# A change to a kernel

A Trainium2 kernel in raw Bass. Each change is traced through the code before it is run; then its result is given, and at the end why.

## The inputs

The reference program's inputs, by name, type and shape:

~~~text
L0_attn_x: float32 [4, 512, 512]
L0_attn_wq: float32 [2048, 512]
L0_attn_wk: float32 [512, 512]
L0_attn_wv: float32 [512, 512]
L0_attn_wo: float32 [512, 2048]
L0_attn_q_norm_w: float32 [2048]
L0_attn_k_norm_w: float32 [512]
L0_ffn_gate_w: float32 [1408, 512]
L0_ffn_up_w: float32 [1408, 512]
L0_ffn_down_w: float32 [512, 1408]
L0_ffn_gate_s: float32 [1408]
L0_ffn_up_s: float32 [1408]
L0_ffn_down_s: float32 [512]
~~~

## The kernel

This version passes the check below. Parts that the changes do not touch are left out, as marked.

~~~python
from contextlib import ExitStack
import concourse.bass as bass
import numpy as np
from concourse import mybir
F32 = mybir.dt.float32
F32R = mybir.dt.float32r
F16 = mybir.dt.float16
ACT = mybir.ActivationFunctionType
ALU = mybir.AluOpType
P = 128
B, T, D = 4, 512, 512
H, G, HD = 32, 8, 64
REP = H // G
WINDOW = 256
INTER = 1408
KC = D // P
TT = T // P
QC, KVC = H * HD // P, G * HD // P
WQKV = (H + 2 * G) * HD
NB = WINDOW // P + 1
WIN = NB * P
IC = INTER // P
RMS_EPS, LN_EPS = 1e-6, 1e-5
BIG = 1e30
VSCALE = 1024.0
NGEMM = QC + KVC + TT
NSQ = QC + KVC - 2
WBLOCKS = WQKV // T
UNITS = 2 * TT * REP
LAG = TT + 1
STEP = 6
START = 2
RING = 4
PIECE = 3
DMA = 16
RATIO = 2.0 ** (-8.0 / H)
TINY = 1e-30
CONSTANTS = 6
def projection_schedule():
    k0, q = QC, iter(range(QC))
    order = [("gemm", n) for n in range(k0 + 2)] + [("root", 0)]
    for n, count in zip(range(k0 + 2, NGEMM), (3, 3, 3, 3, 2, 2)):
        order += [("norm", next(q)) for _ in range(count)] + [("gemm", n)]
        if n == k0 + KVC + 1:
            order.append(("root", 1))
    return order + [("norm", f) for f in range(QC, QC + KVC)]
def feed_forward_pieces():
    return [(kind, c, min(PIECE, IC - c)) for c in range(0, IC, PIECE) for kind in ("gate", "up", "down")]
SCHEDULE = projection_schedule()
PIECES = feed_forward_pieces()
def attention_loops(eng, attend):
    attend(0)
    with eng.Fori(1, LAG) as n:
# ... lines 54 to 61 left out
def at_least(eng, sem, value):
    if isinstance(value, int) and value <= 0:
        return
    eng.wait_ge(sem, value)
def part_products(a_hi, a_lo, b_hi, b_lo):
    return ((a_hi, b_hi), (a_lo, b_hi), (a_hi, b_lo))
def window(i):
    first = max(0, i - NB + 1)
    return first, i - first + 1, (first - i + NB - 1) * P
def qk_stores(b, f):
    per_q, per_k = 2 * DMA, 4 * DMA
    in_batch = per_q * (f // 2) if f < QC else per_q * (QC // 2) + per_k * ((f - QC) // 2)
    return (per_q * (QC // 2) + per_k * (KVC // 2)) * b + in_batch
def sandwich_layer(nc, x, wqT, wkT, wvT, woT, q_norm, k_norm, gateT, upT, downT, gate_s, up_s, down_s, out):
    x_t = x.rearrange("b (i p) d -> b p i d", p=P)
    out_t = out.rearrange("b (i p) d -> b p i d", p=P)
    x_flat = x.rearrange("b (i p) d -> (b i) p d", p=P)
    q_scr = nc.dram_tensor("q_scr", [B * H, HD, 2, T], F32, kind="Internal").ap()
    k_scr = nc.dram_tensor("k_scr", [B * G, HD, 2, 2, T], F32, kind="Internal").ap()
    v_scr = nc.dram_tensor("v_scr", [B * G, P, TT, 2 * HD], F16, kind="Internal").ap()
    o_scr = nc.dram_tensor("o_scr", [B * TT, TT, P, 2 * REP * HD], F32, kind="Internal").ap()
    vn_scr = nc.dram_tensor("vn_scr", [P, G * HD], F32, kind="Internal").ap()
    z_scr = nc.dram_tensor("z_scr", [B * TT, P, D], F32, kind="Internal").ap()
    with ExitStack() as ctx:
        def sb(scope, name, shape, dt=F32):
            return scope.enter_context(nc.sbuf_tensor(name, shape, dt))
        def sem(name):
            return ctx.enter_context(nc.semaphore(name))
        def sems(names):
            return [sem(name) for name in names.split()]
        bank = [ctx.enter_context(nc.psum_tensor(f"bank{i}", [P, 512], F32)) for i in range(8)]
# ... lines 93 to 99 left out
        eps_rms = sb(ctx, "eps_rms", [P, 1])
        eps_tiny = sb(ctx, "eps_tiny", [P, 1])
        warm = sb(ctx, "warm", [P, 1])
        with ExitStack() as s1:
            w_hi = sb(s1, "w_hi", [P, KC, WQKV], F32R)
            w_lo = sb(s1, "w_lo", [P, KC, WQKV], F32R)
            w_stage = sb(s1, "w_stage", [P, 2, KC, T])
            xT_hi = sb(s1, "xT_hi", [P, KC, T], F32R)
            xT_lo = sb(s1, "xT_lo", [P, KC, T], F32R)
            x_in = sb(s1, "x_in", [P, TT, D])
            raw = sb(s1, "raw", [P, QC + KVC, T])
            square = sb(s1, "square", [P, 2, T])
            sum_sq = sb(s1, "sum_sq", [P, 2, T])
            inv_rms = sb(s1, "inv_rms", [P, 2, T])
            qk_hi = sb(s1, "qk_hi", [P, 2, T], F32R)
            qk_lo = sb(s1, "qk_lo", [P, 2, T], F32R)
            v_out = sb(s1, "v_out", [P, G, 2, HD], F16)
            qn_raw = sb(s1, "qn_raw", [P, QC])
            norm_w = sb(s1, "norm_w", [P, QC + KVC])
        with ExitStack() as s2:
            wo_hi = sb(s2, "wo_hi", [P, QC, D], F32R)
            wo_lo = sb(s2, "wo_lo", [P, QC, D], F32R)
            wo_stage = sb(s2, "wo_stage", [P, 2, D])
            q_st = sb(s2, "q_st", [P, 2, REP, T], F32R)
            k_st = sb(s2, "k_st", [P, 2, 2, T], F32R)
            v_st = sb(s2, "v_st", [P, 2, TT, 2 * HD], F16)
            dist = sb(s2, "dist", [P, WIN])
            slopes = sb(s2, "slopes", [P, H + 4 * REP])
            v_norm = sb(s2, "v_norm", [P, G + 2, HD])
            bias = sb(s2, "bias", [P, 2, REP, WIN])
            u_sb = sb(s2, "u_sb", [P, RING, WIN])
            low = sb(s2, "low", [P, RING])
            p_sb = sb(s2, "p_sb", [P, RING, WIN])
# ... lines 133 to 143 left out
            x_res = sb(s2, "x_res", [P, D])
            y_n = sb(s2, "y_n", [P, D])
            z_out = sb(s2, "z_out", [P, D])
        with ExitStack() as s4:
            gu_hi = sb(s4, "gu_hi", [P, KC, 2, INTER], F32R)
            gu_lo = sb(s4, "gu_lo", [P, KC, 2, INTER], F32R)
            dn_hi = sb(s4, "dn_hi", [P, IC, D], F32R)
# ... lines 151 to 164 left out
        const_ready, x_loaded, norm_loaded, norm_ready, vn_stored = sems(
            "const_ready x_loaded norm_loaded norm_ready vn_stored")
# ... lines 167 to 169 left out
        ln_stats, ln_moments, ln_var, ln_rstd, ln_done = sems("ln_stats ln_moments ln_var ln_rstd ln_done")
        xT_psum, xT_hi_ready, xT_ready, gemm_done = sems("xT_psum xT_hi_ready xT_ready gemm_done")
        raw_ready, sq_ready, acc_ready, ssq_psum, root_ready, inv_ready = sems(
            "raw_ready sq_ready acc_ready ssq_psum root_ready inv_ready")
        scaled, qk_hi_ready, qk_ready, v_hi_ready, v_ready, v_stored = sems(
            "scaled qk_hi_ready qk_ready v_hi_ready v_ready v_stored")
        qk_stored = sems("qk_stored0 qk_stored1")
        held = sem("held")
        heads_loaded, o_stored, wo_loaded = sems("heads_loaded0 heads_loaded1"), sems("o_stored0 o_stored1"), sems("wo_loaded0 wo_loaded1")
        dist_ready, bias_ready, vn_loaded = sems("dist_ready bias_ready vn_loaded")
        s_psum, u_ready, p_ready, pT_psum, pT_hi_ready, pT_ready, pv_done = sems(
            "s_psum u_ready p_ready pT_psum pT_hi_ready pT_ready pv_done")
        inv_sum_ready, o_low_ready, o_raw_ready, o_mid_ready, o_ready = sems(
            "inv_sum_ready o_low_ready o_raw_ready o_mid_ready o_ready")
        wo_hi_ready, wo_ready, tile_loaded, res1_loaded, oT_psum, oT_hi_ready, oT_ready, oT_used = sems(
            "wo_hi_ready wo_ready tile_loaded res1_loaded oT_psum oT_hi_ready oT_ready oT_used")
# ... lines 186 to 203 left out
        def hold(eng):
            eng.sem_inc(held, 1)
        @block.sync
        def _(sp):
# ... lines 208 to 217 left out
            def project(b, last=False):
                if not last:
                    sp.wait_ge(xT_psum, KC * b + KC)
                    sp.dma_start(x_in[:], x_t[bass.ds(b + 1, 1)].rearrange("a p i d -> p (a i) d")).then_inc(x_loaded, DMA)
                for kind, n in SCHEDULE:
                    if kind == "gemm" and n == QC and isinstance(b, int) and b == 0:
                        sp.wait_ge(v_norm_ready, 1)
                        sp.dma_start(vn_scr, raw[:, QC + KVC - 1]).then_inc(vn_stored, DMA)
                    if kind == "gemm" and n >= QC + KVC:
                        i = n - QC - KVC
                        sp.wait_ge(v_ready, TT * b + i + 1)
                        sp.dma_start(v_scr[bass.ds(b * G, G), :, i].rearrange("g p n -> p g n"),
                                     v_out[:].rearrange("p g t d -> p g (t d)")).then_inc(v_stored, DMA)
                    if kind == "norm":
                        sp.wait_ge(qk_ready, (QC + KVC) * b + n + 1)
                        for part, tile in enumerate((qk_hi, qk_lo)):
                            src = tile[:, n % 2].bitcast(F32)
                            if n < QC:
                                sp.dma_start(q_scr[bass.ds(b * H + 2 * n, 2), :, part].rearrange("h d n -> (h d) n"), src).then_inc(qk_stored[n % 2], DMA)
                            else:
                                for copy in range(2):
                                    sp.dma_start(k_scr[bass.ds(b * G + 2 * (n - QC), 2), :, copy, part].rearrange("h d n -> (h d) n"), src).then_inc(qk_stored[n % 2], DMA)
            project(0)
            with sp.Fori(1, B - 1) as b:
                project(b)
            project(B - 1, last=True)
            def stage1_stored(eng):
                for s in range(2):
                    eng.wait_ge(qk_stored[s], qk_stores(B, 0))
                eng.wait_ge(v_stored, DMA * B * TT)
                eng.wait_ge(vn_stored, DMA)
            stage1_stored(sp)
            def load_heads(n, s):
                at_least(sp, pv_done, UNITS * (n - 1) + UNITS // 2 * (s + 1))
                g = 2 * n + s
                sp.dma_start(k_st[:, s].bitcast(F32),
                             k_scr[bass.ds(g, 1)].rearrange("a d c t n -> (a d c) t n")).then_inc(heads_loaded[s], DMA)
                sp.dma_start(q_st[:, s].bitcast(F32),
                             q_scr[bass.ds(g * REP, REP)].rearrange("h d t n -> (d t) h n")).then_inc(heads_loaded[s], DMA)
                sp.dma_start(v_st[:, s],
                             v_scr[bass.ds(g, 1)].rearrange("a p i n -> (a p) i n")).then_inc(heads_loaded[s], DMA)
            def store_o(n, s, tiles):
                for i in tiles:
                    sp.wait_ge(o_ready, 2 * TT * n + TT * s + i + 1)
                    sp.dma_start(o_scr[bass.ds(n, 1), i, :, s * REP * HD:(s + 1) * REP * HD].rearrange("a p c -> (a p) c"),
                                 o_out[:, i % 2].rearrange("p r d -> p (r d)")).then_inc(o_stored[i % 2], DMA)
# ... lines 264 to 266 left out
            def load_residual(t):
                at_least(sp, z_ready, t)
                sp.dma_start(x_res[:], x_flat[bass.ds(t, 1)].rearrange("a p d -> (a p) d")).then_inc(res1_loaded, DMA)
            def store_z(t):
                sp.wait_ge(z_ready, t + 1)
                sp.dma_start(z_scr[bass.ds(t, 1)].rearrange("a p d -> (a p) d"), z_out[:]).then_inc(z_stored, DMA)
            def attend(n, tile=None):
                load_heads(n, 0)
                if tile is not None:
                    for k in range(2):
                        sp.wait_ge(o_stored[k], DMA * (4 * (n - 1) + 2 - k))
                    hold(sp)
                    load_o(*tile)
                store_o(n - 1, 0, [TT - 1])
                store_o(n - 1, 1, range(TT - 1))
                load_heads(n, 1)
                store_o(n - 1, 1, [TT - 1])
                store_o(n, 0, [0])
                if tile is not None:
                    t = TT * tile[0] + tile[1]
                    if not isinstance(t, int):
                        store_z(t - 1)
                    load_residual(t)
                store_o(n, 0, range(1, TT - 1))
            load_heads(0, 0)
            load_heads(0, 1)
            sp.dma_start(v_norm[:, 0:G].rearrange("p g d -> p (g d)"), vn_scr).then_inc(vn_loaded, DMA)
            sp.dma_start(v_norm[:, G:G + 2].rearrange("p g d -> p (g d)"), vn_scr[:, 0:2 * HD]).then_inc(vn_loaded, DMA)
            for i in range(TT):
                for c in range(QC // TT * i, QC // TT * (i + 1)):
                    at_least(sp, wo_ready, c - 1)
                    sp.dma_start(wo_stage[:, c % 2], woT[P * c:P * c + P, :]).then_inc(wo_loaded[c % 2], DMA)
                if i < TT - 1:
                    store_o(0, 0, [i])
            with sp.Fori(1, LAG) as n:
                attend(n)
            attend(LAG, (0, 0))
            with sp.Fori(1, TT) as i:
                attend(LAG + i, (0, i))
# ... lines 306 to 351 left out
        def _(pool):
# ... lines 353 to 358 left out
            nc.gpsimd.affine_select(out=ident[:], in_=ident[:], compare_op=ALU.not_equal, fill=1.0, base=0,
                                    pattern=[[-1, P]], channel_multiplier=1).then_inc(const_ready, 1)
            def inverse_root(count, var_ready, value, done):
                pool.wait_ge(var_ready, value)
                nc.gpsimd.tensor_tensor(out=rstd[:, 0:count], in0=var_eps[:, 0:count], in1=minus_half[:, 0:count],
                                        op=ALU.pow).then_inc(done, 1)
            with pool.Fori(0, B) as b:
                inverse_root(TT, ln_var, b + 1, ln_rstd)
            for s in range(2):
                pool.wait_ge(qk_stored[s], qk_stores(B, 0))
            pool.wait_ge(v_stored, DMA * B * TT)
            nc.gpsimd.iota(dist[:], pattern=[[-1, WIN]], base=WINDOW, channel_multiplier=1,
                           allow_small_or_imprecise_dtypes=True).then_inc(dist_ready, 1)
            for h in range(H + 4 * REP):
                nc.gpsimd.memset(slopes[:, h:h + 1], float(np.float32(RATIO ** (h % H)))).then_inc(dist_ready, 1)
            pool.wait_ge(dist_ready, 1 + H + 4 * REP)
            nc.gpsimd.affine_select(out=dist[:], in_=dist[:], compare_op=ALU.is_ge, fill=BIG, base=WINDOW,
                                    pattern=[[-1, WIN]], channel_multiplier=1).then_inc(dist_ready, 1)
            pool.wait_ge(dist_ready, 2 + H + 4 * REP)
            nc.gpsimd.affine_select(out=dist[:], in_=dist[:], compare_op=ALU.is_ge, fill=BIG, base=0,
                                    pattern=[[1, WIN]], channel_multiplier=-1).then_inc(dist_ready, 1)
            pool.wait_ge(dist_ready, 3 + H + 4 * REP)
            def make_bias(n, q, s):
                at_least(pool, u_ready, UNITS * (n - 1) + UNITS // 2 * (s + 1))
                hold(pool)
                nc.gpsimd.tensor_tensor(out=bias[:, s], in0=dist[:].unsqueeze(1).broadcast_to([P, REP, WIN]),
                                        in1=slopes[:, bass.ds(2 * REP * q + REP * s, REP)].unsqueeze(2).broadcast_to([P, REP, WIN]),
                                        op=ALU.mult).then_inc(bias_ready, 1)
            def finish_o(n, q, s, i):
                a = 2 * TT * n + TT * s + i
                pool.wait_ge(inv_sum_ready, a + 1)
                pool.wait_ge(o_raw_ready, a + 1)
                at_least(pool, o_ready, a)
                nc.gpsimd.tensor_tensor(out=o_mid[:], in0=o_raw[:, i % 2],
                                        in1=inv_sum[:, i % 2].unsqueeze(2).broadcast_to([P, REP, HD]),
                                        op=ALU.mult).then_inc(o_mid_ready, 1)
                pool.wait_ge(o_mid_ready, a + 1)
                at_least(pool, o_stored[i % 2], DMA * (TT * n + TT // 2 * s + i // 2))
                hold(pool)
                nc.gpsimd.tensor_tensor(out=o_out[:, i % 2], in0=o_mid[:],
                                        in1=v_norm[:, bass.ds(2 * q + s, 1)].broadcast_to([P, REP, HD]),
                                        op=ALU.mult).then_inc(o_ready, 1)
            def split_wo(c):
                pool.wait_ge(wo_loaded[c % 2], DMA * (c // 2 + 1))
                nc.gpsimd.tensor_copy(wo_hi[:, c], wo_stage[:, c % 2]).then_inc(wo_hi_ready, 1)
                pool.wait_ge(wo_hi_ready, c + 1)
                nc.gpsimd.tensor_tensor(out=wo_lo[:, c], in0=wo_stage[:, c % 2], in1=wo_hi[:, c].bitcast(F32),
                                        op=ALU.subtract).then_inc(wo_ready, 1)
            def add_residual(t):
                pool.wait_ge(y_normed, t + 1)
                pool.wait_ge(res1_loaded, DMA * (t + 1))
                at_least(pool, z_stored, DMA * t)
                nc.gpsimd.tensor_tensor(out=z_out[:], in0=y_n[:], in1=x_res[:], op=ALU.add).then_inc(z_ready, 1)
            def attend(n, q, tile=None):
                for i in range(TT // 2, TT):
                    finish_o(n - 1, q - 1, 1, i)
                make_bias(n, q, 1)
                for i in range(TT):
                    finish_o(n, q, 0, i)
                    if i == 0 and tile is not None and not (isinstance(tile, int) and tile == 0):
                        add_residual(tile - 1)
                make_bias(n + 1, q + 1, 0)
                for i in range(TT // 2):
                    finish_o(n, q, 1, i)
                if tile is not None:
                    inverse_root(1, y_var, tile + 1, y_rstd)
            make_bias(0, 0, 0)
            make_bias(0, 0, 1)
            pool.wait_ge(vn_loaded, 2 * DMA)
            for i in range(TT):
                for c in range(QC // TT * i, QC // TT * (i + 1)):
                    split_wo(c)
                finish_o(0, 0, 0, i)
            make_bias(1, 1, 0)
            for i in range(TT // 2):
                finish_o(0, 0, 1, i)
            with pool.Fori(1, LAG) as n:
                attend(n, n)
            attend(LAG, 1, 0)
            with pool.Fori(1, TT) as i:
                attend(LAG + i, i + 1, i)
# ... lines 440 to 462 left out
        def _(act):
            act.wait_ge(const_ready, CONSTANTS)
            nc.scalar.activation(warm[:], ones[:, 0:1], ACT.Sqrt)
            def round_xT(b):
                for kc in range(KC):
                    act.wait_ge(xT_psum, KC * b + kc + 1)
                    nc.scalar.activation(xT_hi[:, kc], bank[4 + kc % 2][:], ACT.Copy).then_inc(xT_hi_ready, 1)
            def norm_of_v():
                act.wait_ge(w_loaded[1], DMA * WBLOCKS // 2)
                for kc in range(KC):
                    nc.scalar.activation(raw[:, QC + kc], w_stage[:, 1, kc], ACT.Square).then_inc(v_squared, 1)
                act.wait_ge(v_norm_psum, 1)
                nc.scalar.activation(raw[:, QC + KVC - 1], bank[7][:], ACT.Sqrt, scale=VSCALE ** -2,
                                     bias=eps_tiny[:]).then_inc(v_norm_ready, 1)
            def project(b, last=False):
                first = isinstance(b, int) and b == 0
                for kind, n in SCHEDULE:
                    if kind == "norm":
                        act.wait_ge(scaled, (QC + KVC) * b + n + 1)
                        at_least(act, qk_stored[n % 2], qk_stores(b, n))
                        nc.scalar.activation(qk_hi[:, n % 2], raw[:, n], ACT.Copy).then_inc(qk_hi_ready, 1)
                    elif kind == "root":
                        act.wait_ge(ssq_psum, 2 * b + n + 1)
                        if first and n == 1:
                            act.wait_ge(v_scaled, 1)
                        nc.scalar.activation(inv_rms[:, n], bank[6 + n][:], ACT.Sqrt, scale=1.0 / (D if n else H * HD),
                                             bias=eps_rms[:]).then_inc(root_ready, 1)
                    elif kind == "gemm" and n < QC + KVC:
                        if first and n == QC:
                            norm_of_v()
                        if first and n == QC + KVC - 1:
                            act.wait_ge(vn_stored, DMA)
                            act.wait_ge(v_inv_ready, 1)
                        act.wait_ge(gemm_done, NGEMM * b + n + 1)
                        at_least(act, qk_ready, (QC + KVC) * (b - 1) + n + 1)
                        nc.scalar.activation(raw[:, n], bank[n % 4][:], ACT.Copy).then_inc(raw_ready, 1)
                        if n in (0, QC):
                            at_least(act, ssq_psum, 2 * (b - 1) + n // QC + 1)
                            dst = sum_sq[:, n // QC]
                        else:
                            m = n - 1 - n // QC
                            at_least(act, acc_ready, NSQ * b + m - 1)
                            dst = square[:, m % 2]
                        nc.scalar.activation(dst, bank[n % 4][:], ACT.Square).then_inc(sq_ready, 1)
                    elif kind == "gemm":
                        i = n - QC - KVC
                        act.wait_ge(gemm_done, NGEMM * b + n + 1)
                        at_least(act, v_stored, DMA * (TT * b + i))
                        nc.scalar.activation(v_out[:, :, 0], bank[n % 4][:].rearrange("p (g d) -> p g d", g=G),
                                             ACT.Copy).then_inc(v_hi_ready, 1)
                if not last:
                    round_xT(b + 1)
            round_xT(0)
            project(0)
            with act.Fori(1, B - 1) as b:
                project(b)
            project(B - 1, last=True)
            nc.scalar.activation(warm[:], ones[:, 0:1], ACT.Exp)
            def exps(n, u):
                A, i, r = UNITS * n + u, u // REP % TT, u % REP
                a, w = 2 * TT * n + u // REP, P * window(i)[1]
# ... lines 524 to 544 left out
            def attend(n, tile=None):
                for u in range(UNITS):
                    for lag, work in ((2, round_pT), (0, exps), (5, copy_low)):
                        nn, uu = (n, u - lag) if u >= lag else (n - 1, UNITS + u - lag)
                        if not (isinstance(nn, int) and nn < 0) and (work is not copy_low or uu % REP == REP - 1):
                            work(nn, uu)
                    m, at = divmod(u - START - 1, STEP)
                    if tile is not None and m in range(4) and at == 0:
                        round_oT(tile, m)
# ... lines 554 to 566 left out
            def feed_forward(m, last=False):
                for c in range(IC):
                    C = IC * m + c
# ... lines 570 to 591 left out
        def _(dve):
# ... lines 593 to 615 left out
            def split_weights(j):
                hi, lo = (w[:, :, T * j:T * j + T] for w in (w_hi, w_lo))
                dve.wait_ge(w_loaded[j % 2], DMA * (j // 2 + 1))
                if j == WBLOCKS - 1:
                    dve.wait_ge(v_norm_ready, 1)
                    nc.vector.reciprocal(inv_rms[:, 1], raw[:, QC + KVC - 1]).then_inc(v_inv_ready, 1)
                    dve.wait_ge(v_inv_ready, 1)
                    nc.vector.tensor_tensor(w_stage[:, 1], w_stage[:, 1], inv_rms[:, 1:2].broadcast_to([P, KC, T]), ALU.mult).then_inc(v_scaled, 1)
                    dve.wait_ge(v_scaled, 1)
                nc.vector.tensor_copy(hi, w_stage[:, j % 2]).then_inc(w_hi_ready, 1)
                dve.wait_ge(w_hi_ready, j + 1)
                nc.vector.tensor_tensor(lo, w_stage[:, j % 2], hi.bitcast(F32), ALU.subtract).then_inc(w_ready, 1)
            def split_raw(b, f):
                dve.wait_ge(qk_hi_ready, (QC + KVC) * b + f + 1)
                nc.vector.tensor_tensor(qk_lo[:, f % 2], raw[:, f], qk_hi[:, f % 2].bitcast(F32), ALU.subtract).then_inc(qk_ready, 1)
            def project(b, last=False):
                first = isinstance(b, int) and b == 0
                for kind, n in SCHEDULE:
                    if kind == "norm":
                        dve.wait_ge(inv_ready, 2 * b + n // QC + 1)
                        nc.vector.scalar_tensor_tensor(raw[:, n], raw[:, n], norm_w[:, n:n + 1], inv_rms[:, n // QC],
                                                       ALU.mult, ALU.mult).then_inc(scaled, 1)
                        if n not in (0, QC):
                            split_raw(b, n - 1)
                        if n in (QC - 1, QC + KVC - 1):
                            split_raw(b, n)
                    elif kind == "root":
                        dve.wait_ge(root_ready, 2 * b + n + 1)
                        nc.vector.reciprocal(inv_rms[:, n], inv_rms[:, n]).then_inc(inv_ready, 1)
                    elif n < QC + KVC:
                        if first and n % 4 == 0:
                            split_weights(n // 4)
                        if first and n == QC + 2:
                            split_weights(WBLOCKS - 1)
                        if not last and n == QC:
                            stats_x(b + 1)
                        if n not in (0, QC):
                            m = n - 1 - n // QC
                            dve.wait_ge(sq_ready, (QC + KVC) * b + n + 1)
                            at_least(dve, acc_ready, NSQ * b + m)
                            nc.vector.tensor_tensor(sum_sq[:, n // QC], sum_sq[:, n // QC], square[:, m % 2], ALU.add).then_inc(acc_ready, 1)
                        if not last and n == QC + KVC - 1:
                            norm_x(b + 1)
                    else:
                        dve.wait_ge(v_hi_ready, TT * b + n - QC - KVC + 1)
                        nc.vector.tensor_tensor(v_out[:, :, 1], bank[n % 4][:].rearrange("p (g d) -> p g d", g=G), v_out[:, :, 0],
                                                ALU.subtract).then_inc(v_ready, 1)
                if not last:
                    split_xT(b + 1)
# ... lines 665 to 671 left out
            with dve.Fori(1, B - 1) as b:
                project(b)
            project(B - 1, last=True)
            def add_bias(n, u):
                A, i = UNITS * n + u, u // REP % TT
                _, tiles, at = window(i)
                w = P * tiles
# ... lines 679 to 712 left out
            def attend(n, tile=None):
                for u in range(UNITS):
                    add_bias(n, u)
                    for lag, work in ((2, split_pT), (1, invert_sums), (6, add_low)):
                        nn, uu = (n, u - lag) if u >= lag else (n - 1, UNITS + u - lag)
                        if not (isinstance(nn, int) and nn < 0) and (work is split_pT or uu % REP == REP - 1):
                            work(nn, uu)
                    m, at = divmod(u - START - 2, STEP)
                    if tile is not None and m in range(4) and at == 0:
                        split_oT(tile, m)
                    if u == START and tile is not None and not (isinstance(tile, int) and tile == 0):
                        norm_y(tile - 1, bank[7])
                if tile is not None:
                    stats_y(tile, bank[7])
# ... lines 727 to 752 left out
            def feed_forward(m, last=False):
                first = isinstance(m, int) and m == 0
                for c in range(IC):
                    C = IC * m + c
# ... lines 757 to 790 left out
        def _(pe):
# ... lines 792 to 844 left out
            def scores(n, u):
                A, s, i, r = UNITS * n + u, 2 * u // UNITS, u // REP % TT, u % REP
                key, tiles, _ = window(i)
                w = P * tiles
                if u % (UNITS // 2) == 0:
                    pe.wait_ge(heads_loaded[s], 3 * DMA * (n + 1))
                at_least(pe, u_ready, A - 1)
                for part in range(2):
                    mm = nc.tensor.matmul(bank[u % 2][:, 0:w], q_st[:, s, r, P * i:P * i + P],
# ... lines 854 to 892 left out
            def attend(n, tile=None):
                for u in range(UNITS):
                    scores(n, u)
                    for lag, work in ((2, transpose_p), (4, weigh_values)):
                        nn, uu = (n, u - lag) if u >= lag else (n - 1, UNITS + u - lag)
                        if not (isinstance(nn, int) and nn < 0):
                            work(nn, uu)
                    if tile is not None:
                        m, at = divmod(u - START, STEP)
                        if m in range(4) and at == 0:
                            transpose_o(tile, m)
                        m, at = divmod(u - START - 4, STEP)
                        if m in range(4):
                            if m == 0 and at == 0:
                                at_least(pe, y_normed, tile)
                                if isinstance(tile, int):
                                    pe.wait_ge(wo_ready, QC)
                            project_o(tile, m, (2 * at, 2 * at + 1), bank[7])
# ... lines 911 to 934 left out
            def gate_and_up(m, c):
                C = IC * m + c
# ... lines 937 to 970 left out
def kernel(L0_attn_x, L0_attn_wq, L0_attn_wk, L0_attn_wv, L0_attn_wo, L0_attn_q_norm_w, L0_attn_k_norm_w,
# ... lines 972 to 974 left out
    def columns(a):
        return a.reshape(-1, P).T
# ... lines 977 to 984 left out
    args = {name: nc.dram_tensor(name, a.shape, mybir.dt.from_np(a.dtype), kind="ExternalInput").ap() for name, a in arrays.items()}
    out = nc.dram_tensor("out", (B, T, D), F32, kind="ExternalOutput").ap()
# ... lines 987 to 990 left out
~~~

## The check

Each version is built for the chip and then run in the instruction-level simulator with its race detector on. The run must end, and the outputs must be finite and agree with the reference within bounds. A version can fail by a data race, a semaphore race, a deadlock, NaN or inf, wrong values, a read of memory that it has not written, or a refusal by the build. The simulator fills memory that was never written with NaN and refuses most reads of bytes that still belong to an earlier tile.

## Change 1, to the kernel above

~~~diff
--- before.py
+++ after.py
@@ -25,6 +25,8 @@
 VSCALE = 1024.0
 NGEMM = QC + KVC + TT
 NSQ = QC + KVC - 2
+QK_RING = 4
+LATE = 14
 WBLOCKS = WQKV // T
 UNITS = 2 * TT * REP
 LAG = TT + 1
@@ -37,13 +39,17 @@
 TINY = 1e-30
 CONSTANTS = 6
 def projection_schedule():
-    k0, q = QC, iter(range(QC))
-    order = [("gemm", n) for n in range(k0 + 2)] + [("root", 0)]
-    for n, count in zip(range(k0 + 2, NGEMM), (3, 3, 3, 3, 2, 2)):
-        order += [("norm", next(q)) for _ in range(count)] + [("gemm", n)]
-        if n == k0 + KVC + 1:
+    order, norms, late = [], iter(range(LATE)), iter(range(LATE, QC + KVC))
+    for n in range(NGEMM):
+        order.append(("gemm", n))
+        order += [("late norm", f) for _, f in zip(range(2), late)]
+        if n == QC + 1:
+            order.append(("root", 0))
+        if n > QC:
+            order += [("norm", f) for _, f in zip(range(2), norms)]
+        if n == QC + KVC + 1:
             order.append(("root", 1))
-    return order + [("norm", f) for f in range(QC, QC + KVC)]
+    return order
 def feed_forward_pieces():
     return [(kind, c, min(PIECE, IC - c)) for c in range(0, IC, PIECE) for kind in ("gate", "up", "down")]
 SCHEDULE = projection_schedule()
@@ -69,15 +75,13 @@
     first = max(0, i - NB + 1)
     return first, i - first + 1, (first - i + NB - 1) * P
 def qk_stores(b, f):
-    per_q, per_k = 2 * DMA, 4 * DMA
-    in_batch = per_q * (f // 2) if f < QC else per_q * (QC // 2) + per_k * ((f - QC) // 2)
-    return (per_q * (QC // 2) + per_k * (KVC // 2)) * b + in_batch
+    return DMA * ((QC + KVC) // QK_RING * b + f // QK_RING)
 def sandwich_layer(nc, x, wqT, wkT, wvT, woT, q_norm, k_norm, gateT, upT, downT, gate_s, up_s, down_s, out):
     x_t = x.rearrange("b (i p) d -> b p i d", p=P)
     out_t = out.rearrange("b (i p) d -> b p i d", p=P)
     x_flat = x.rearrange("b (i p) d -> (b i) p d", p=P)
     q_scr = nc.dram_tensor("q_scr", [B * H, HD, 2, T], F32, kind="Internal").ap()
-    k_scr = nc.dram_tensor("k_scr", [B * G, HD, 2, 2, T], F32, kind="Internal").ap()
+    k_scr = nc.dram_tensor("k_scr", [B * G, HD, 2, T], F32, kind="Internal").ap()
     v_scr = nc.dram_tensor("v_scr", [B * G, P, TT, 2 * HD], F16, kind="Internal").ap()
     o_scr = nc.dram_tensor("o_scr", [B * TT, TT, P, 2 * REP * HD], F32, kind="Internal").ap()
     vn_scr = nc.dram_tensor("vn_scr", [P, G * HD], F32, kind="Internal").ap()
@@ -100,10 +104,13 @@
         eps_rms = sb(ctx, "eps_rms", [P, 1])
         eps_tiny = sb(ctx, "eps_tiny", [P, 1])
         warm = sb(ctx, "warm", [P, 1])
+        dist = sb(ctx, "dist", [P, WIN])
+        slopes = sb(ctx, "slopes", [P, H + 4 * REP])
+        early = ctx.enter_context(ExitStack())
+        bias = sb(early, "bias", [P, 2, REP, WIN])
         with ExitStack() as s1:
             w_hi = sb(s1, "w_hi", [P, KC, WQKV], F32R)
             w_lo = sb(s1, "w_lo", [P, KC, WQKV], F32R)
-            w_stage = sb(s1, "w_stage", [P, 2, KC, T])
             xT_hi = sb(s1, "xT_hi", [P, KC, T], F32R)
             xT_lo = sb(s1, "xT_lo", [P, KC, T], F32R)
             x_in = sb(s1, "x_in", [P, TT, D])
@@ -111,22 +118,20 @@
             square = sb(s1, "square", [P, 2, T])
             sum_sq = sb(s1, "sum_sq", [P, 2, T])
             inv_rms = sb(s1, "inv_rms", [P, 2, T])
-            qk_hi = sb(s1, "qk_hi", [P, 2, T], F32R)
-            qk_lo = sb(s1, "qk_lo", [P, 2, T], F32R)
-            v_out = sb(s1, "v_out", [P, G, 2, HD], F16)
+            v_out = sb(s1, "v_out", [P, 2, G, 2, HD], F16)
             qn_raw = sb(s1, "qn_raw", [P, QC])
             norm_w = sb(s1, "norm_w", [P, QC + KVC])
+            with ExitStack() as before_norms:
+                w_stage = sb(before_norms, "w_stage", [P, 2, KC, T])
+            qk = sb(s1, "qk", [P, QK_RING, 2, T], F32R)
         with ExitStack() as s2:
             wo_hi = sb(s2, "wo_hi", [P, QC, D], F32R)
             wo_lo = sb(s2, "wo_lo", [P, QC, D], F32R)
-            wo_stage = sb(s2, "wo_stage", [P, 2, D])
+            wo_stage = sb(s2, "wo_stage", [P, TT, D])
             q_st = sb(s2, "q_st", [P, 2, REP, T], F32R)
             k_st = sb(s2, "k_st", [P, 2, 2, T], F32R)
             v_st = sb(s2, "v_st", [P, 2, TT, 2 * HD], F16)
-            dist = sb(s2, "dist", [P, WIN])
-            slopes = sb(s2, "slopes", [P, H + 4 * REP])
             v_norm = sb(s2, "v_norm", [P, G + 2, HD])
-            bias = sb(s2, "bias", [P, 2, REP, WIN])
             u_sb = sb(s2, "u_sb", [P, RING, WIN])
             low = sb(s2, "low", [P, RING])
             p_sb = sb(s2, "p_sb", [P, RING, WIN])
@@ -144,6 +149,7 @@
             x_res = sb(s2, "x_res", [P, D])
             y_n = sb(s2, "y_n", [P, D])
             z_out = sb(s2, "z_out", [P, D])
+        early.close()
         with ExitStack() as s4:
             gu_hi = sb(s4, "gu_hi", [P, KC, 2, INTER], F32R)
             gu_lo = sb(s4, "gu_lo", [P, KC, 2, INTER], F32R)
@@ -171,11 +177,10 @@
         xT_psum, xT_hi_ready, xT_ready, gemm_done = sems("xT_psum xT_hi_ready xT_ready gemm_done")
         raw_ready, sq_ready, acc_ready, ssq_psum, root_ready, inv_ready = sems(
             "raw_ready sq_ready acc_ready ssq_psum root_ready inv_ready")
-        scaled, qk_hi_ready, qk_ready, v_hi_ready, v_ready, v_stored = sems(
-            "scaled qk_hi_ready qk_ready v_hi_ready v_ready v_stored")
-        qk_stored = sems("qk_stored0 qk_stored1")
+        scaled, qk_hi_ready, qk_ready, v_hi_ready, v_ready = sems("scaled qk_hi_ready qk_ready v_hi_ready v_ready")
+        qk_stored, v_stored = sems("qk_stored0 qk_stored1 qk_stored2 qk_stored3"), sems("v_stored0 v_stored1")
         held = sem("held")
-        heads_loaded, o_stored, wo_loaded = sems("heads_loaded0 heads_loaded1"), sems("o_stored0 o_stored1"), sems("wo_loaded0 wo_loaded1")
+        heads_loaded, o_stored, wo_loaded = sems("heads_loaded0 heads_loaded1"), sems("o_stored0 o_stored1"), sem("wo_loaded")
         dist_ready, bias_ready, vn_loaded = sems("dist_ready bias_ready vn_loaded")
         s_psum, u_ready, p_ready, pT_psum, pT_hi_ready, pT_ready, pv_done = sems(
             "s_psum u_ready p_ready pT_psum pT_hi_ready pT_ready pv_done")
@@ -220,38 +225,41 @@
                     sp.wait_ge(xT_psum, KC * b + KC)
                     sp.dma_start(x_in[:], x_t[bass.ds(b + 1, 1)].rearrange("a p i d -> p (a i) d")).then_inc(x_loaded, DMA)
                 for kind, n in SCHEDULE:
-                    if kind == "gemm" and n == QC and isinstance(b, int) and b == 0:
+                    if kind == "gemm" and n == QC + 1 and isinstance(b, int) and b == 0:
                         sp.wait_ge(v_norm_ready, 1)
                         sp.dma_start(vn_scr, raw[:, QC + KVC - 1]).then_inc(vn_stored, DMA)
                     if kind == "gemm" and n >= QC + KVC:
                         i = n - QC - KVC
                         sp.wait_ge(v_ready, TT * b + i + 1)
                         sp.dma_start(v_scr[bass.ds(b * G, G), :, i].rearrange("g p n -> p g n"),
-                                     v_out[:].rearrange("p g t d -> p g (t d)")).then_inc(v_stored, DMA)
+                                     v_out[:, i % 2].rearrange("p g t d -> p g (t d)")).then_inc(v_stored[i % 2], DMA)
+                    if kind == "root" and n == 0 and last:
+                        stage1_stored(b)
+                        sp.wait_ge(vn_stored, DMA)
                     if kind == "norm":
-                        sp.wait_ge(qk_ready, (QC + KVC) * b + n + 1)
-                        for part, tile in enumerate((qk_hi, qk_lo)):
-                            src = tile[:, n % 2].bitcast(F32)
-                            if n < QC:
-                                sp.dma_start(q_scr[bass.ds(b * H + 2 * n, 2), :, part].rearrange("h d n -> (h d) n"), src).then_inc(qk_stored[n % 2], DMA)
-                            else:
-                                for copy in range(2):
-                                    sp.dma_start(k_scr[bass.ds(b * G + 2 * (n - QC), 2), :, copy, part].rearrange("h d n -> (h d) n"), src).then_inc(qk_stored[n % 2], DMA)
+                        store_qk(b, n)
+                    if kind == "late norm" and not (isinstance(b, int) and b == 0):
+                        store_qk(b - 1, n)
+            def store_qk(b, f):
+                sp.wait_ge(qk_ready, (QC + KVC) * b + f + 1)
+                scr, head = (q_scr, b * H + 2 * f) if f < QC else (k_scr, b * G + 2 * (f - QC))
+                sp.dma_start(scr[bass.ds(head, 2)].rearrange("h d t n -> (h d) t n"),
+                             qk[:, f % QK_RING].bitcast(F32)).then_inc(qk_stored[f % QK_RING], DMA)
+            def stage1_stored(batches):
+                for s in range(QK_RING):
+                    sp.wait_ge(qk_stored[s], qk_stores(batches, 0))
+                for s in range(2):
+                    sp.wait_ge(v_stored[s], DMA * batches * TT // 2)
             project(0)
             with sp.Fori(1, B - 1) as b:
                 project(b)
             project(B - 1, last=True)
-            def stage1_stored(eng):
-                for s in range(2):
-                    eng.wait_ge(qk_stored[s], qk_stores(B, 0))
-                eng.wait_ge(v_stored, DMA * B * TT)
-                eng.wait_ge(vn_stored, DMA)
-            stage1_stored(sp)
             def load_heads(n, s):
                 at_least(sp, pv_done, UNITS * (n - 1) + UNITS // 2 * (s + 1))
                 g = 2 * n + s
-                sp.dma_start(k_st[:, s].bitcast(F32),
-                             k_scr[bass.ds(g, 1)].rearrange("a d c t n -> (a d c) t n")).then_inc(heads_loaded[s], DMA)
+                for copy in range(2):
+                    sp.dma_start(k_st[copy:P:2, s].bitcast(F32),
+                                 k_scr[bass.ds(g, 1)].rearrange("a d t n -> (a d) t n")).then_inc(heads_loaded[s], DMA)
                 sp.dma_start(q_st[:, s].bitcast(F32),
                              q_scr[bass.ds(g * REP, REP)].rearrange("h d t n -> (d t) h n")).then_inc(heads_loaded[s], DMA)
                 sp.dma_start(v_st[:, s],
@@ -270,8 +278,14 @@
             def store_z(t):
                 sp.wait_ge(z_ready, t + 1)
                 sp.dma_start(z_scr[bass.ds(t, 1)].rearrange("a p d -> (a p) d"), z_out[:]).then_inc(z_stored, DMA)
-            def attend(n, tile=None):
+            def load_wo(group):
+                at_least(sp, wo_ready, TT * group)
+                sp.dma_start(wo_stage[:], woT.rearrange("(g c p) d -> g p c d", g=QC // TT, p=P)[bass.ds(group, 1)]
+                             .rearrange("a p c d -> p (a c) d")).then_inc(wo_loaded, DMA)
+            def attend(n, tile=None, wo=False):
                 load_heads(n, 0)
+                if wo:
+                    load_wo(n)
                 if tile is not None:
                     for k in range(2):
                         sp.wait_ge(o_stored[k], DMA * (4 * (n - 1) + 2 - k))
@@ -288,18 +302,19 @@
                         store_z(t - 1)
                     load_residual(t)
                 store_o(n, 0, range(1, TT - 1))
+            sp.wait_ge(gemm_done, NGEMM * B)
             load_heads(0, 0)
             load_heads(0, 1)
             sp.dma_start(v_norm[:, 0:G].rearrange("p g d -> p (g d)"), vn_scr).then_inc(vn_loaded, DMA)
             sp.dma_start(v_norm[:, G:G + 2].rearrange("p g d -> p (g d)"), vn_scr[:, 0:2 * HD]).then_inc(vn_loaded, DMA)
-            for i in range(TT):
-                for c in range(QC // TT * i, QC // TT * (i + 1)):
-                    at_least(sp, wo_ready, c - 1)
-                    sp.dma_start(wo_stage[:, c % 2], woT[P * c:P * c + P, :]).then_inc(wo_loaded[c % 2], DMA)
-                if i < TT - 1:
-                    store_o(0, 0, [i])
-            with sp.Fori(1, LAG) as n:
-                attend(n)
+            for f in range(LATE, QC + KVC):
+                store_qk(B - 1, f)
+            load_wo(0)
+            stage1_stored(B)
+            store_o(0, 0, range(TT - 1))
+            with sp.Fori(1, LAG - 1) as n:
+                attend(n, wo=True)
+            attend(LAG - 1)
             attend(LAG, (0, 0))
             with sp.Fori(1, TT) as i:
                 attend(LAG + i, (0, i))
@@ -362,11 +377,7 @@
                 pool.wait_ge(var_ready, value)
                 nc.gpsimd.tensor_tensor(out=rstd[:, 0:count], in0=var_eps[:, 0:count], in1=minus_half[:, 0:count],
                                         op=ALU.pow).then_inc(done, 1)
-            with pool.Fori(0, B) as b:
-                inverse_root(TT, ln_var, b + 1, ln_rstd)
-            for s in range(2):
-                pool.wait_ge(qk_stored[s], qk_stores(B, 0))
-            pool.wait_ge(v_stored, DMA * B * TT)
+            inverse_root(TT, ln_var, 1, ln_rstd)
             nc.gpsimd.iota(dist[:], pattern=[[-1, WIN]], base=WINDOW, channel_multiplier=1,
                            allow_small_or_imprecise_dtypes=True).then_inc(dist_ready, 1)
             for h in range(H + 4 * REP):
@@ -378,6 +389,8 @@
             nc.gpsimd.affine_select(out=dist[:], in_=dist[:], compare_op=ALU.is_ge, fill=BIG, base=0,
                                     pattern=[[1, WIN]], channel_multiplier=-1).then_inc(dist_ready, 1)
             pool.wait_ge(dist_ready, 3 + H + 4 * REP)
+            with pool.Fori(1, B) as b:
+                inverse_root(TT, ln_var, b + 1, ln_rstd)
             def make_bias(n, q, s):
                 at_least(pool, u_ready, UNITS * (n - 1) + UNITS // 2 * (s + 1))
                 hold(pool)
@@ -398,23 +411,28 @@
                 nc.gpsimd.tensor_tensor(out=o_out[:, i % 2], in0=o_mid[:],
                                         in1=v_norm[:, bass.ds(2 * q + s, 1)].broadcast_to([P, REP, HD]),
                                         op=ALU.mult).then_inc(o_ready, 1)
-            def split_wo(c):
-                pool.wait_ge(wo_loaded[c % 2], DMA * (c // 2 + 1))
-                nc.gpsimd.tensor_copy(wo_hi[:, c], wo_stage[:, c % 2]).then_inc(wo_hi_ready, 1)
-                pool.wait_ge(wo_hi_ready, c + 1)
-                nc.gpsimd.tensor_tensor(out=wo_lo[:, c], in0=wo_stage[:, c % 2], in1=wo_hi[:, c].bitcast(F32),
+            def split_wo(group, i):
+                chunk = bass.ds(TT * group + i, 1)
+                pool.wait_ge(wo_loaded, DMA * (group + 1))
+                hold(pool)
+                nc.gpsimd.tensor_copy(wo_hi[:, chunk], wo_stage[:, i:i + 1]).then_inc(wo_hi_ready, 1)
+                pool.wait_ge(wo_hi_ready, TT * group + i + 1)
+                hold(pool)
+                nc.gpsimd.tensor_tensor(out=wo_lo[:, chunk], in0=wo_stage[:, i:i + 1], in1=wo_hi[:, chunk].bitcast(F32),
                                         op=ALU.subtract).then_inc(wo_ready, 1)
             def add_residual(t):
                 pool.wait_ge(y_normed, t + 1)
                 pool.wait_ge(res1_loaded, DMA * (t + 1))
                 at_least(pool, z_stored, DMA * t)
                 nc.gpsimd.tensor_tensor(out=z_out[:], in0=y_n[:], in1=x_res[:], op=ALU.add).then_inc(z_ready, 1)
-            def attend(n, q, tile=None):
+            def attend(n, q, tile=None, wo=False):
                 for i in range(TT // 2, TT):
                     finish_o(n - 1, q - 1, 1, i)
                 make_bias(n, q, 1)
                 for i in range(TT):
                     finish_o(n, q, 0, i)
+                    if wo:
+                        split_wo(n - 1, i)
                     if i == 0 and tile is not None and not (isinstance(tile, int) and tile == 0):
                         add_residual(tile - 1)
                 make_bias(n + 1, q + 1, 0)
@@ -426,14 +444,12 @@
             make_bias(0, 0, 1)
             pool.wait_ge(vn_loaded, 2 * DMA)
             for i in range(TT):
-                for c in range(QC // TT * i, QC // TT * (i + 1)):
-                    split_wo(c)
                 finish_o(0, 0, 0, i)
             make_bias(1, 1, 0)
             for i in range(TT // 2):
                 finish_o(0, 0, 1, i)
             with pool.Fori(1, LAG) as n:
-                attend(n, n)
+                attend(n, n, wo=True)
             attend(LAG, 1, 0)
             with pool.Fori(1, TT) as i:
                 attend(LAG + i, i + 1, i)
@@ -467,20 +483,26 @@
                 for kc in range(KC):
                     act.wait_ge(xT_psum, KC * b + kc + 1)
                     nc.scalar.activation(xT_hi[:, kc], bank[4 + kc % 2][:], ACT.Copy).then_inc(xT_hi_ready, 1)
-            def norm_of_v():
+            def square_v():
                 act.wait_ge(w_loaded[1], DMA * WBLOCKS // 2)
                 for kc in range(KC):
                     nc.scalar.activation(raw[:, QC + kc], w_stage[:, 1, kc], ACT.Square).then_inc(v_squared, 1)
+            def norm_of_v():
                 act.wait_ge(v_norm_psum, 1)
                 nc.scalar.activation(raw[:, QC + KVC - 1], bank[7][:], ACT.Sqrt, scale=VSCALE ** -2,
                                      bias=eps_tiny[:]).then_inc(v_norm_ready, 1)
+            def norm(b, f):
+                act.wait_ge(scaled, (QC + KVC) * b + f + 1)
+                at_least(act, qk_stored[f % QK_RING], qk_stores(b, f))
+                nc.scalar.activation(qk[:, f % QK_RING, 0], raw[:, f], ACT.Copy).then_inc(qk_hi_ready, 1)
             def project(b, last=False):
                 first = isinstance(b, int) and b == 0
                 for kind, n in SCHEDULE:
                     if kind == "norm":
-                        act.wait_ge(scaled, (QC + KVC) * b + n + 1)
-                        at_least(act, qk_stored[n % 2], qk_stores(b, n))
-                        nc.scalar.activation(qk_hi[:, n % 2], raw[:, n], ACT.Copy).then_inc(qk_hi_ready, 1)
+                        norm(b, n)
+                    elif kind == "late norm":
+                        if not first:
+                            norm(b - 1, n)
                     elif kind == "root":
                         act.wait_ge(ssq_psum, 2 * b + n + 1)
                         if first and n == 1:
@@ -488,6 +510,8 @@
                         nc.scalar.activation(inv_rms[:, n], bank[6 + n][:], ACT.Sqrt, scale=1.0 / (D if n else H * HD),
                                              bias=eps_rms[:]).then_inc(root_ready, 1)
                     elif kind == "gemm" and n < QC + KVC:
+                        if first and n == QC - 1:
+                            square_v()
                         if first and n == QC:
                             norm_of_v()
                         if first and n == QC + KVC - 1:
@@ -507,8 +531,8 @@
                     elif kind == "gemm":
                         i = n - QC - KVC
                         act.wait_ge(gemm_done, NGEMM * b + n + 1)
-                        at_least(act, v_stored, DMA * (TT * b + i))
-                        nc.scalar.activation(v_out[:, :, 0], bank[n % 4][:].rearrange("p (g d) -> p g d", g=G),
+                        at_least(act, v_stored[i % 2], DMA * (TT // 2 * b + i // 2))
+                        nc.scalar.activation(v_out[:, i % 2, :, 0], bank[n % 4][:].rearrange("p (g d) -> p g d", g=G),
                                              ACT.Copy).then_inc(v_hi_ready, 1)
                 if not last:
                     round_xT(b + 1)
@@ -517,6 +541,8 @@
             with act.Fori(1, B - 1) as b:
                 project(b)
             project(B - 1, last=True)
+            for f in range(LATE, QC + KVC):
+                norm(B - 1, f)
             nc.scalar.activation(warm[:], ones[:, 0:1], ACT.Exp)
             def exps(n, u):
                 A, i, r = UNITS * n + u, u // REP % TT, u % REP
@@ -627,26 +653,31 @@
                 nc.vector.tensor_tensor(lo, w_stage[:, j % 2], hi.bitcast(F32), ALU.subtract).then_inc(w_ready, 1)
             def split_raw(b, f):
                 dve.wait_ge(qk_hi_ready, (QC + KVC) * b + f + 1)
-                nc.vector.tensor_tensor(qk_lo[:, f % 2], raw[:, f], qk_hi[:, f % 2].bitcast(F32), ALU.subtract).then_inc(qk_ready, 1)
+                nc.vector.tensor_tensor(qk[:, f % QK_RING, 1], raw[:, f], qk[:, f % QK_RING, 0].bitcast(F32), ALU.subtract).then_inc(qk_ready, 1)
+            def norm(b, f):
+                dve.wait_ge(inv_ready, 2 * b + f // QC + 1)
+                nc.vector.scalar_tensor_tensor(raw[:, f], raw[:, f], norm_w[:, f:f + 1], inv_rms[:, f // QC],
+                                               ALU.mult, ALU.mult).then_inc(scaled, 1)
+                if f:
+                    split_raw(b, f - 1)
+                if f == QC + KVC - 1:
+                    split_raw(b, f)
             def project(b, last=False):
                 first = isinstance(b, int) and b == 0
                 for kind, n in SCHEDULE:
                     if kind == "norm":
-                        dve.wait_ge(inv_ready, 2 * b + n // QC + 1)
-                        nc.vector.scalar_tensor_tensor(raw[:, n], raw[:, n], norm_w[:, n:n + 1], inv_rms[:, n // QC],
-                                                       ALU.mult, ALU.mult).then_inc(scaled, 1)
-                        if n not in (0, QC):
-                            split_raw(b, n - 1)
-                        if n in (QC - 1, QC + KVC - 1):
-                            split_raw(b, n)
+                        norm(b, n)
+                    elif kind == "late norm":
+                        if not first:
+                            norm(b - 1, n)
                     elif kind == "root":
                         dve.wait_ge(root_ready, 2 * b + n + 1)
                         nc.vector.reciprocal(inv_rms[:, n], inv_rms[:, n]).then_inc(inv_ready, 1)
                     elif n < QC + KVC:
-                        if first and n % 4 == 0:
-                            split_weights(n // 4)
-                        if first and n == QC + 2:
-                            split_weights(WBLOCKS - 1)
+                        if first and n == 0:
+                            split_weights(0)
+                        if first and n % 4 == 1:
+                            split_weights(n // 4 + 1)
                         if not last and n == QC:
                             stats_x(b + 1)
                         if n not in (0, QC):
@@ -658,7 +689,7 @@
                             norm_x(b + 1)
                     else:
                         dve.wait_ge(v_hi_ready, TT * b + n - QC - KVC + 1)
-                        nc.vector.tensor_tensor(v_out[:, :, 1], bank[n % 4][:].rearrange("p (g d) -> p g d", g=G), v_out[:, :, 0],
+                        nc.vector.tensor_tensor(v_out[:, (n - QC) % 2, :, 1], bank[n % 4][:].rearrange("p (g d) -> p g d", g=G), v_out[:, (n - QC) % 2, :, 0],
                                                 ALU.subtract).then_inc(v_ready, 1)
                 if not last:
                     split_xT(b + 1)
@@ -672,6 +703,8 @@
             with dve.Fori(1, B - 1) as b:
                 project(b)
             project(B - 1, last=True)
+            for f in range(LATE, QC + KVC):
+                norm(B - 1, f)
             def add_bias(n, u):
                 A, i = UNITS * n + u, u // REP % TT
                 _, tiles, at = window(i)
@@ -847,7 +880,7 @@
                 key, tiles, _ = window(i)
                 w = P * tiles
                 if u % (UNITS // 2) == 0:
-                    pe.wait_ge(heads_loaded[s], 3 * DMA * (n + 1))
+                    pe.wait_ge(heads_loaded[s], 4 * DMA * (n + 1))
                 at_least(pe, u_ready, A - 1)
                 for part in range(2):
                     mm = nc.tensor.matmul(bank[u % 2][:, 0:w], q_st[:, s, r, P * i:P * i + P],
~~~

### Trace

1. Hunks in order.
- Constants: `QK_RING = 4`, `LATE = 14`.
- `projection_schedule`: adds the kind "late norm"; norms 14..19 of a batch move into the next one.
- `qk_stores`: one store per tile, ring of four. `k_scr` loses its copy axis.
- SBUF: `dist`, `slopes` move to `ctx`, `bias` to `early`; `w_stage` shares bytes with the new `qk`; `v_out` gets two slots; `wo_stage` becomes [P, 4, D].
- Semaphores: `qk_stored` x4, `v_stored` x2, a single `wo_loaded`.
- sync: `store_qk`, `stage1_stored(batches)`, two k loads, `load_wo(group)` in `attend`, late stores.
- Pool: `dist` built early; `split_wo(group, i)` moved into `attend`.
- ACT and DVE: `square_v`, `norm`, a late tail, new weight-split places.
- PE: `4 * DMA * (n + 1)`.

2. Schedule. QC=16, KVC=4, NGEMM=24. Late norms 14,15 follow gemm 0, 16,17 follow gemm 1, 18,19 follow gemm 2. Root 0 follows gemm 17, and norms run in pairs from 0,1 at n=17 to 12,13 at n=23: 14 in all. Late norms of batch b-1 read `raw[:, 14..19]` before gemm 14 of batch b rewrites them, and `inv_rms` before its roots. How PE treats the new kind lies in left-out lines of `project`.

3. Could the late norms block? On DVE, `norm(b, 14)` issues its multiply and then `split_raw(b, 13)`. ACT has already issued hi copy 13, whose guard is `qk_stored[1]` >= 16(5b+3), met by stores 1, 5, 9. sync's `store_qk(b, 13)` waits for `qk_ready` 20b+14, which DVE gives at the first late norm. That norm needs no DMA queued behind this store. For b=3 the DVE tail supplies it. Closed.

4. `qk` over `w_stage`. The last weight split is j=5 at DVE n=17 (17 % 4 == 1). DVE's multiply for norm 0 comes later in its FIFO, and ACT writes `qk[:, 0, 0]` only after `act.wait_ge(scaled, ...)`. ACT's own reads in `square_v` are covered by the same wait: DVE raises `scaled` after it has waited for `v_norm_ready`, which ACT raises after those reads. The splits fall at n=0,1,5,9,13,17, each before the gemm that first needs its block. Closed.

5. Stores and loads. `v_out` slot i%2 waits for 16(2b + i//2): at b=0, i=2 that is 16, the store of i=0. `k_st[copy:P:2, s]` takes 64 rows at partitions copy+2d, matching the old `(a d c)` order; the partition step is in dim 0, where the Trainium skill's DMA page says the partition is taken from. Four DMAs per pair agree with PE's 4 * 16. `load_heads(0, ...)` reads batch 0, covered by `stage1_stored(b)` with b=3 (240 and 96).

6. Stage overlay. Relative to the `s1` base, `q_st` covers 73728..90112, `k_st` up to 98304, `v_st` and `v_norm` up to 102912. These are the bytes of `w_hi`, `w_lo` and `xT_hi`, whose PE reads `sp.wait_ge(gemm_done, NGEMM * B)` orders. `raw` starts at 122880. Bank 0 is free for `scores` because sync already waited for `v_ready` 16 before issuing the head loads. Closed for the printed tiles.

7. Space. `s1`: 49152 + 49152 + 8192 + 8192 + 8192 + 40960 + 4096 + 4096 + 4096 + 4096 + 64 + 80 + 16384 = 196752. Adding `bias` 12288, `dist` 1536 and `slopes` 192 gives 210768. The Trainium skill's SBUF page gives about 208 KiB usable, so about 2,000 bytes remain for the constants. Those on lines 93 to 99 are left out, so the total cannot be formed. A refusal is possible, not shown.

8. `wo` chain. `load_wo(0)` needs no wait, since its value is 0. In `attend(n, wo=True)` sync does `load_heads(n, 0)`, then `load_wo(n)`, whose first line is `at_least(sp, wo_ready, TT * group)`. For n=1 that is `wo_ready` >= 4. Who supplies those four? Only `split_wo(0, 0..3)`. The Pool prologue no longer splits; the calls are `split_wo(n - 1, i)` inside `attend(n, n, wo=True)`, so all four lie in Pool's `attend(1)`.

9. Can Pool reach them while sync stands there? Before the loop sync has issued `store_o(0, 0, range(TT - 1))`: tiles 0, 1, 2. That leaves `o_stored[0]` = 32 and `o_stored[1]` = 16.
- Pool `finish_o(0, 0, 0, 3)`: needs `o_stored[1]` >= 16*(0+0+1) = 16. Met.
- Pool `finish_o(0, 0, 1, 0)`: needs `o_stored[0]` >= 16*(0+2+0) = 32. Met.
- Pool `finish_o(0, 0, 1, 1)`: needs `o_stored[1]` >= 16*(0+2+0) = 32. The second increment is the store of tile (0, 0, 3).
That store is `store_o(n - 1, 0, [TT - 1])` in sync's `attend(1)`, after `load_wo(n)`.

10. Could anything break the circle? `at_least` drops only integer values at or below zero; inside `Fori` the value is 4n with n=1, so the wait is real. `wait_ge` is on the same sequencer that must issue the store, and later instructions do not pass it. Pool is stopped in its prologue at `finish_o(0, 0, 1, 1)`, before `attend(1)` and before any `split_wo`. The old code avoided this: Pool's prologue splits preceded each `finish_o`, and sync's wo loads lay before its loop. `load_heads(1, 0)` only asks for `pv_done` >= 16, half a unit group, so sync does reach `load_wo(1)` once PE gets there. If it did not, that would itself be a stop.

11. Remaining places. The total of 16 splits matches PE's `wo_ready` QC, and the loads for groups 0..3 match `wo_loaded` 16*(group+1). `early.close()` puts `s4` over `bias`; the waits before the s4 writes are left out. `stage1_stored(B)` asks for 320 and 128, equal to what is issued.

12. Ranking. The certain fault is the cycle: sync waits for `wo_ready` 4 before storing o tile (0, 0, 3), while Pool waits for that store before its first `split_wo`. It holds on every schedule. The tight SBUF total is an earlier way to fail and rests on unseen constants. The forecast is a deadlock at the first trip of the attention loop.

Verdict before the run: it deadlocks (chance of passing: 3 in 100).

### Result

The version deadlocked.

~~~text
DeadlockException: Deadlock detected!
simulate(): machine quiescent with 10 timeline(s) still parked — deadlock:
  Core 0: PL waits for SP, SP waits for PL.
  The program has branches, so an instruction said to be still to come may never run.
  Core 0: PL is stuck at I-1381 (EventSemaphore, just before kernel.py:411): o_stored1 (Sem144) is 16 and must be >= 32. SP I-504 (DMACopy, kernel.py:270) would add 16, but comes 4 instructions after I-14867, where SP is stuck; 26 more instructions would add to it.
  Core 0: SP is stuck at I-14867 (FusedRegOps, just before kernel.py:283): wo_ready (Sem162) is 0 and must be >= 4. PL I-1482 (TensorTensor, kernel.py:421) would add 1, but comes 35 instructions after I-1381, where PL is stuck; 3 more instructions would add to it.
  Core 0: ACT is stuck at I-3383 (EventSemaphore, just before kernel.py:554): u_ready (Sem150) is 37 and must be >= 38. DVE I-15175 (ISA, kernel.py:717) adds 1 on each pass of its loop, and DVE is stuck in that loop at I-6361; 159 more instructions would add to it.
  Core 0: PE is stuck at I-10374 (Matmult, kernel.py:886): u_ready (Sem150) is 37 and must be >= 38. DVE I-15175 (ISA, kernel.py:717) adds 1 on each pass of its loop, and DVE is stuck in that loop at I-6361; 159 more instructions would add to it.
  Core 0: DVE is stuck
~~~

## Trying a fix

Steps 8 to 10 found it: SP's I-14867 is `load_wo(1)` wanting `wo_ready` 4, PL's I-1381 is `finish_o(0, 0, 1, 1)` wanting `o_stored1` 32. `load_wo(n)` must follow store (n, 0, 1), which the group's last split needs; hence the end of `attend`.

~~~diff
--- before.py
+++ after.py
@@ -285,6 +285,4 @@
             def attend(n, tile=None, wo=False):
                 load_heads(n, 0)
-                if wo:
-                    load_wo(n)
                 if tile is not None:
                     for k in range(2):
@@ -303,4 +301,6 @@
                     load_residual(t)
                 store_o(n, 0, range(1, TT - 1))
+                if wo:
+                    load_wo(n)
             sp.wait_ge(gemm_done, NGEMM * B)
             load_heads(0, 0)
~~~

At the end of `attend(n)`, both head halves and stores through (n, 0, 2) are issued. Pool's `finish_o(n, 0, 3)` needs only store (n, 0, 1), so all four splits of group n - 1 can finish and supply `wo_ready` 4n. Counts and space are unchanged. Later attention trips run for the first time; an unseen overlay race or a second stall is the remaining risk, and it is moderate. Chance of passing: 80 in 100.

The patched version passed the check.

The run confirms that the moved `load_wo(n)` cures the cycle, and no second fault appeared; the patched version was not run on a chip. The overlay worry did not come true.

"needs only store (n, 0, 1)" holds among the stores alone: `finish_o` also waits for `inv_sum_ready`, `o_raw_ready` and `o_ready`. The patch moves the next group's load behind the trip's stores, and the rest of the change stays.

## Why change 1 failed

A wait on an in-order queue may name only progress that needs nothing behind it. The rule comes from the code. Before the change Pool split each group's chunks ahead of `finish_o(0, 0, 0, i)`, so their count needed no store behind the wait.

The waits are the program's own semaphore waits, so a chip would hang too (not run); the Trainium skill's page on debugging hangs lists an unsatisfiable set of semaphore waits.

The trace in hindsight. The forecast of a deadlock was right, and by the true cause.

Step 6 is false in one place: "These are the bytes of `w_hi`, `w_lo` and `xT_hi`". `w_hi` ends at 49152 and `q_st` starts at 73728, so the range 73728 to 102912 lies over `w_lo` and `xT_hi` only. Its conclusion is unaffected.

The run settles step 7's open doubt: the kernel was built, so it fits. The late-norm handling by PE (step 2) and the waits before the s4 writes (step 11) rested on left-out lines; the patched version leaves those lines as they are and passes.

To carry over. When a load that waits for a staging buffer to be freed, or the work that frees the buffer, is moved, check that this work needs nothing queued behind the load's wait on its in-order queue, starting with the first loop trip after the prologue.
